# A change to a kernel

A Trainium2 kernel in raw Bass. Each change is traced through the code before it is run; then its result is given, and at the end why.

## The inputs

From the reference program:

~~~python
kernel_name = 'mk_flamingo_gated_d2_seqx_r8_969ed3'
~~~

The reference program's inputs, by name, type and shape:

~~~text
x: float32 [4, 256, 256]
ctx_2048: float32 [4, 512, 256]
mask_BxSxS2_ff0: float32 [4, 256, 512]
g_xattn: float32 [2]
g_ffn: float32 [2]
L0_xattn_wq: float32 [256, 256]
L0_xattn_bq: float32 [256]
L0_xattn_wk: float32 [256, 256]
L0_xattn_bk: float32 [256]
L0_xattn_wv: float32 [256, 256]
L0_xattn_bv: float32 [256]
L0_xattn_wo: float32 [256, 256]
L0_xattn_bo: float32 [256]
L0_ffn_gate_w: float32 [60, 256]
L0_ffn_shared_gate_w: float32 [1, 256]
L0_ffn_w13: float32 [60, 352, 256]
L0_ffn_w2: float32 [60, 256, 176]
L0_ffn_se_gate_up_w: float32 [1408, 256]
L0_ffn_se_down_w: float32 [256, 704]
L1_xattn_decay: float32 []
L1_xattn_W_in: float32 [256, 256]
L1_xattn_b_in: float32 [256]
L1_xattn_W_out: float32 [256, 256]
L1_xattn_b_out: float32 [256]
L1_xattn_gamma: float32 [256]
L1_xattn_beta: float32 [256]
L1_ffn_gate_w: float32 [8, 256]
L1_ffn_router_bias: float32 [8]
L1_ffn_W1: float32 [8, 256, 176]
L1_ffn_W3: float32 [8, 256, 176]
L1_ffn_W2: float32 [8, 176, 256]
L1_ffn_sw1: float32 [352, 256]
L1_ffn_sw3: float32 [352, 256]
L1_ffn_sw2: float32 [256, 352]
~~~

## The kernel

This version passes the check below. Parts that the changes do not touch are left out, as marked.

~~~python
from contextlib import ExitStack
import concourse.bass as bass
from concourse import mybir
P = 128
F32 = mybir.dt.float32
BF16 = mybir.dt.bfloat16
I32 = mybir.dt.int32
U32 = mybir.dt.uint32
ALU = mybir.AluOpType
ACT = mybir.ActivationFunctionType
AX = mybir.AxisListType
B, S, D = 4, 256, 256
L = 512
H, DH = 16, 16
TOK = B * S
NT = TOK // P
CC = D // P
LT = L // P
QT = S // P
HT = NT // 2
MIX = ((0, QT), (QT, HT), (HT, NT))
LN_EPS = 1e-5
Q_EPS = 1e-8
MAGIC = 12582912.0
# ... lines 25 to 30 stand in the diff
    def __init__(self, n, experts, top, shared, own_tiles):
        self.n, self.E, self.K, self.shared = n, experts, top, shared
        self.own = own_tiles
        rounds = -(-((TOK * top - experts) // P + experts) // NB)
        self.main = experts if own_tiles else (rounds - 1) * NB
# ... lines 36 to 46 stand in the diff
ROWS = ("bq", "bv", "bo", "b_out", "gamma", "beta")
NSC = 2 + 2 + 1 + L1.E
class Steps:
    def __init__(self, engine, sem, base=0):
        self.engine, self.sem, self.base, self.n = engine, sem, base, 0
    def add(self, instruction, by=1):
        instruction.then_inc(self.sem, by)
        self.n += by
    def wait(self):
        self.engine.wait_ge(self.sem, self.base + self.n)
    def done(self, instruction):
        self.add(instruction)
        self.wait()
def build(nc, T, out):
    with ExitStack() as ctx:
        def sb(name, shape, dt=F32):
            return ctx.enter_context(nc.sbuf_tensor(name, shape, dt))
# ... lines 64 to 71 stand in the diff
            n = 1
            for m in shape:
                n *= m
            names = "abcd"[:len(shape)]
            v = stage[:, at[0]:at[0] + n].rearrange(f"p ({' '.join(names)}) -> p {' '.join(names)}", **dict(zip(names, shape)))
            at[0] += n
# ... lines 78 to 84 stand in the diff
        codes = sb("codes", [P, 2 * QT, D], BF16)
        codesT = sb("codesT", [P, CC, 2 * QT, P], BF16)
        st = sb("st", [P, NT, 6])
        mv = sb("mv", [P, NT, 2])
        rstd = sb("rstd", [P, NT])
# ... lines 90 to 96 left out
        tg = sb("tg", [P, 4])
        colb = sb("colb", [P, 2, CC])
        ident = sb("ident", [P, P])
        identb = sb("identb", [P, P], BF16)
# ... lines 101 to 107 stand in the diff
        sw = sb("sw", [P, 4])
        rsw = sb("rsw", [P, 4])
        diag = part([4, P])
# ... lines 111 to 114 left out
        q_split = part([QT, 2, D])
# ... lines 116 to 133 left out
        at[0] = 0
# ... lines 135 to 143 left out
        EM, KM = L0.E, L0.K
# ... lines 145 to 153 left out
        idxf = sb("idxf", [P, NT, 8])
        hot = part([NT, KM, EM])
        hot2 = part([NT, KM, EM])
        member = sb("member", [P, NT, EM], BF16)
        iota_e = sb("iota_e", [P, EM])
        iota_v = sb("iota_v", [P, 32])
        cnt = sb("cnt", [P, EM])
        ntile = sb("ntile", [P, EM])
        incl = sb("incl", [P, EM])
        base = sb("base", [P, EM])
        over = sb("over", [P, EM])
        pos = part([NT, EM])
        posb = part([NT, EM])
# ... lines 167 to 188 stand in the diff
        ld_x0, ld_x, ld_small, ld_wqo, ld_wkv = map(sem, ("ld_x0", "ld_x", "ld_small", "ld_wqo", "ld_wkv"))
        ld_ctx, ld_mask = [sem("ld_ctx0"), sem("ld_ctx1")], [sem("ld_mask0"), sem("ld_mask1")]
        zeroed = [sem("zeroed0"), sem("zeroed1")]
        pool_step, dve_step, act_step = sem("pool_step"), sem("dve_step"), sem("act_step")
        consts, pads_ready = sem("consts"), sem("pads_ready")
        rstd_ready = sem("rstd_ready")
        setup_dve, code_t, code_ev = sem("setup_dve"), sem("code_t"), sem("code_ev")
        gates_ready, ctx_seen, q_ready = sem("gates_ready"), sem("ctx_seen"), sem("q_ready")
        var_x, xsrc_ready, scales_x, coded_x = map(sem, ("var_x", "xsrc_ready", "scales_x", "coded_x"))
        scales_o, coded_o, x_updated, var_o = map(sem, ("scales_o", "coded_o", "x_updated", "var_o"))
        score_full, scored, t_full, expd = map(sem, ("score_full", "scored", "t_full", "expd"))
        centred_act, centred_dve, av_done, back_done = map(sem, ("centred_act", "centred_dve", "av_done", "back_done"))
        job_full, job_act, job_dve = sem("job_full"), sem("job_act"), sem("job_dve")
        var_act, sdev_ready, shift_ready, applied = sem("var_act"), sem("sdev_ready"), sem("shift_ready"), sem("applied")
        seq_pe, seq_dve, x3_ready = sem("seq_pe"), sem("seq_dve"), sem("x3_ready")
        passed = sem("passed")
        fs = []
        for y in LAYERS:
            fs.append({k: sem(f"{k}{y.n}") for k in (
# ... lines 208 to 222 stand in the diff
        def bc(ap, axis, n):
            v = ap.unsqueeze(axis)
# ... lines 225 to 232 stand in the diff
        SUBS = QT * 4
        STEPS = B * SUBS
        ON_ACT = 2
        JOBS = [(j, 0) for j in ("k0", "k1", "q", "v0", "qt0", "qt1", "v1")]
# ... lines 237 to 250 left out
        def bank_before(j, b):
            at = done_count(j, b) - 1
            same = [x for x in JOBS[:at] if job_bank(*x) == job_bank(j, b)]
            return same[-1] if same else None
        @block.sync
        def _(sp):
            def load_x_tiles(a, b, signal):
                sp.dma_start(x_sb[:, a:b, :], T["x"][a * P:b * P, :].rearrange("(t p) d -> p t d", p=P)).then_inc(signal, 16)
# ... lines 259 to 262 left out
            def shared_weights(y):
                f = fs[y.n]
                sp.dma_start(sh_in[:, :, 0:2 * y.shared], T[f"sh_in{y.n}"]).then_inc(f["ld_sh"], 16)
                for c, (c0, n) in enumerate(y.chunks):
# ... lines 267 to 275 stand in the diff
            sp.dma_start(w_kv[:], T["w_kv"].rearrange("w (c p) d -> p w c d", p=P)).then_inc(ld_wkv, 16)
            sp.dma_start(scal[:], T["scalars"].rearrange("(o r) -> o r", o=1).to_broadcast([P, NSC])).then_inc(ld_small, 16)
# ... lines 278 to 296 left out
            def experts(y):
# ... lines 298 to 312 left out
                pairs = y.main // 2
# ... lines 314 to 317 left out
                for p in range(PAIRS):
                    own = None if y.own else owners(p)
                    load_w(w13, wi, p, p, "ld_w13_", own)
                    load_w(w2, wo, p, p, "ld_w2_", own)
                sp.wait_ge(f["scattered"], 16 * NT * y.K)
# ... lines 323 to 328 stand in the diff
                    if whole:
                        if not y.own:
                            own = owners(p + PAIRS)
                        sp.wait_ge(f["e_up_full"], p * 2 + 2)
# ... lines 333 to 355 stand in the diff
                        sp.wait_ge(f["y_full"], y.main)
                        for s in range(PAIRS):
                            own = owners(pairs + s)
# ... lines 359 to 372 stand in the diff
                                e = sp.value_load(owner[0:1, bass.ds(v, 1)], min_val=0, max_val=y.E - 1)
                                sp.dma_start(w13[:, 0], wi[bass.ds(e, 1)].rearrange("o p c n -> p (o c) n")).then_inc(f["ox_ld"], 16)
# ... lines 375 to 387 stand in the diff
                sp.dma_start(out[q * S:(q + 1) * S, :].rearrange("(t p) d -> p t d", p=P), x_sb[:, q * QT:(q + 1) * QT, :]).then_inc(stored, 16)
            sp.wait_ge(stored, 16 * B)
        @block.gpsimd
        def _(gp):
            step = Steps(gp, pool_step)
            step.done(gp.memset(zeros[:], 0.0))
            gp.sem_inc(consts, 1)
            step.done(gp.memset(ident[:], 0.0))
            step.done(gp.affine_select(out=ident[:], in_=ident[:], compare_op=ALU.not_equal, fill=1.0, base=0,
                                       pattern=[[-1, P]], channel_multiplier=1))
# ... lines 398 to 400 left out
            step.add(gp.affine_select(out=before[:], in_=ones[:], compare_op=ALU.is_gt, fill=0.0, base=0,
                                      pattern=[[1, P]], channel_multiplier=-1))
# ... lines 403 to 408 stand in the diff
                gp.tensor_tensor(rstd[:, 0:QT], vare[:, 0:QT], mhalf[:, 0:QT], ALU.pow).then_inc(rstd_ready, 1)
            def dispatch(y):
                f = fs[y.n]
                for c, (c0, n) in enumerate(y.chunks):
# ... lines 413 to 420 stand in the diff
                                              in_=xn[:, i, :], in_offset=None).then_inc(f["scattered"], 16)
            def collect(y):
                f = fs[y.n]
# ... lines 424 to 439 stand in the diff
                for i in range(QT):
                    step.add(gp.tensor_scalar(buf[:, i, :], buf[:, i, :], mv[:, at + i, 0:1], rstd[:, at + i:at + i + 1],
                                              ALU.subtract, ALU.mult))
                step.wait()
# ... lines 444 to 454 left out
            def code_x(c):
# ... lines 456 to 459 left out
                gp.sem_inc(coded_x, 1)
            def code_o(c):
# ... lines 462 to 464 left out
                quantise(o_src[:, c % 2], QT)
# ... lines 466 to 472 stand in the diff
                step.done(gp.tensor_tensor(y, y, xq, ALU.add))
                gp.sem_inc(x_updated, 1)
                step.done(gp.tensor_copy(xq, y))
                normalise(y, QT, var_o, c + 1)
                step.done(gp.tensor_copy(xnq, y))
                gp.sem_inc(fs[0]["x_ready"], 1)
            power(var_x, 1)
            gp.wait_ge(setup_dve, X0_CODED)
            gp.wait_ge(ld_x, 16)
# ... lines 482 to 499 left out
        def _(dve):
# ... lines 501 to 510 left out
            def normalise(step, src, dst, n, count):
                dve.wait_ge(rstd_ready, count)
                for i in range(n):
                    step.add(V.tensor_scalar(dst(i), src(i), mv[:, i, 0:1], rstd[:, i:i + 1], ALU.subtract, ALU.mult))
                step.wait()
# ... lines 516 to 588 left out
            def finish(c, nt):
# ... lines 590 to 592 left out
                for cc in range(CC):
                    dst = o_src[:, c % 2, nt, :].rearrange("p (c j r d) -> p c r j d", c=CC, j=4, r=2)[:, cc]
# ... lines 595 to 677 left out
            dve.sem_inc(seq_dve, 1)
            take_output(last, 0)
            step.done(V.tensor_tensor(tmp[:, 0:QT, :], tmp[:, 0:QT, :], bc(R["bo"], 1, QT), ALU.add))
            last_x = x_sb[:, NT - QT:NT, :]
# ... lines 682 to 688 stand in the diff
                step.add(V.tensor_tensor(summary[:, 2 * h:2 * h + 2, :], bank[4 + h][:].rearrange("p (b d) -> p b d", b=2),
                                         bc(R["b_out"], 1, 2), ALU.add))
            step.wait()
            dve.sem_inc(seq_dve, 1)
            def route(y):
                f, E, K = fs[y.n], y.E, y.K
# ... lines 695 to 735 left out
                else:
# ... lines 737 to 739 left out
                    for k in range(K):
                        step.add(V.tensor_reduce(wts[:, :, k], hot2[:, :, k, 0:E], AX.X, ALU.add))
                    step.wait()
                    step.done(V.tensor_tensor(rsm[:], wts[:, :, 0], wts[:, :, 1], ALU.add))
# ... lines 744 to 749 stand in the diff
                ps, pb = pos[:, :, 0:E], posb[:, :, 0:E]
# ... lines 751 to 770 left out
                for k in range(K):
                    step.add(V.tensor_reduce(slotf[:, :, k], hot[:, :, k, 0:E], AX.X, ALU.add))
# ... lines 773 to 781 stand in the diff
            def shared(y):
                f = fs[y.n]
                nch = len(y.chunks)
                dve.wait_ge(f["sh_full"], HT)
# ... lines 786 to 790 left out
            def shared_out(y, tiles):
                f = fs[y.n]
                for t in tiles:
                    dve.wait_ge(f["sh_full"], t + 1)
                    gate = tg[:, 3:4] if y.n else sh_gate_x[:, t:t + 1]
                    V.scalar_tensor_tensor(out=x_sb[:, t, :], in0=bank[4 + t % 2][:, 0:D], scalar=gate, in1=x_sb[:, t, :],
                                           op0=ALU.mult, op1=ALU.add).then_inc(f["sh_free"], 1)
            def experts(y):
                f = fs[y.n]
                def take_x(i, u, first):
                    dve.wait_ge(f["xT2_full"], i + 1)
                    if not first:
                        dve.wait_ge(f["e_up_full"], i - NB + 1)
                    V.tensor_copy(xgT[:, u].rearrange("p c n -> p (c n)"), bank[u % 2][:, 0:2 * P]).then_inc(f["xT2_ev"], 1)
                def gated(i, q, first):
                    dve.wait_ge(f["e_silu"], i + 1)
                    if not first:
                        dve.wait_ge(f["hT_full"], i - 1)
                    V.tensor_tensor(e_h[:, q, :], e_act[:, q, :], bank[2 + q][:, I_EXP:2 * I_EXP], ALU.mult).then_inc(f["e_mul"], 1)
                def take_h(i, q, first):
                    dve.wait_ge(f["hT_full"], i + 1)
# ... lines 812 to 836 stand in the diff
                        for i in range(3):
# ... lines 838 to 846 stand in the diff
                        with dve.Fori(0, y.extra) as v:
                            with dve.If(n > v):
                                dve.wait_ge(f["o_silu"], v + 1)
# ... lines 850 to 866 stand in the diff
                    step.add(V.bn_stats(st[:, i, :], src(i)))
# ... lines 868 to 882 left out
            def mix(q, lo, hi):
                tiles, n = range(lo, hi), hi - lo
                y = tmp[:, lo:hi, :]
                xq = x_sb[:, lo:hi, :]
# ... lines 887 to 901 left out
                step.done(V.scalar_tensor_tensor(out=xq, in0=y, scalar=tg[:, 1:2], in1=xq, op0=ALU.mult, op1=ALU.add))
                deviation(lambda i: x_sb[:, lo + i, :], n)
                for_act(n)
# ... lines 905 to 910 stand in the diff
                    if not y.n:
                        mix(q, lo, hi)
        @block.scalar
        def _(act):
# ... lines 915 to 921 stand in the diff
            step.done(A.activation(krow[:], scal[:, 4:5], ACT.Exp, scale=-1.0))
            act.sem_inc(gates_ready, 1)
            def take_k(b, oc):
                act.wait_ge(job_full, done_count(f"k{oc}", b))
                A.activation(kT[:, b % 2, oc, :], bank[job_bank(f"k{oc}", b)][:], ACT.Identity, bias=colb[:, 0, oc:oc + 1]).then_inc(job_act, 1)
# ... lines 927 to 947 left out
            def exponent(s, j):
# ... lines 949 to 951 left out
                A.activation(pT[:, s % 2, j].rearrange("p t n -> p (t n)"), bank[4 + j % 2][:], ACT.Exp,
                             scale=1.0 if j < ON_ACT else -1.0).then_inc(expd, 1)
# ... lines 954 to 958 left out
            for s in range(STEPS):
                b, k = divmod(s, SUBS)
                more = b + 1 < B
# ... lines 962 to 997 left out
            def shared(y):
                f = fs[y.n]
                nch = len(y.chunks)
                for m in range(2 * nch):
# ... lines 1002 to 1010 left out
                    if m == nch - 1:
                        act.wait_ge(f["mem_ready"], 1)
                        for t in range(NT // 2):
                            act.wait_ge(f["sh_full"], t + 1)
                            if y.n == 0:
                                A.activation(sh_y[:, t, :], bank[4 + t % 2][:, 0:D], ACT.Copy, scale=sh_gate[:, t:t + 1]).then_inc(f["sh_free"], 1)
                            else:
                                A.copy(sh_y[:, t, :], bank[4 + t % 2][:, 0:D]).then_inc(f["sh_free"], 1)
            def experts(y):
                f = fs[y.n]
                def silu(i, q, first):
                    act.wait_ge(f["e_up_full"], i + 1)
                    if not first:
                        act.wait_ge(f["e_mul"], i - 1)
# ... lines 1025 to 1032 stand in the diff
                def one(t, u, rounds, more, first_s, first_y):
                    if more:
                        silu(t + 1, (u + 1) % 2, first_s)
                    take_y(t, u, rounds, first_y)
# ... lines 1037 to 1053 left out
                if y.extra:
                    n = act.value_load(nextra[0:1, 0:1], min_val=0, max_val=y.extra)
                    with act.If(n > 0):
                        with act.Fori(0, y.extra) as v:
                            with act.If(n > v):
                                act.wait_ge(f["o_tfull"], v + 1)
                                A.copy(xgT[:, 0].rearrange("p c n -> p (c n)"), bank[0][:, 0:2 * P]).then_inc(f["o_tev"], 1)
                                act.wait_ge(f["o_up"], v + 1)
# ... lines 1062 to 1072 stand in the diff
                act.wait_ge(var_act, roots[0])
                A.activation(sdev[:, 0:n], vare[:, 0:n], ACT.Sqrt).then_inc(sdev_ready, 1)
# ... lines 1075 to 1081 stand in the diff
                for c in range(CC):
                    act.wait_ge(xT_full, q * CC + c + 1)
                    A.copy(xnT[:, c, q * HT * P:(q + 1) * HT * P], bank[4 + c][:]).then_inc(xT_ev, 1)
# ... lines 1085 to 1094 left out
            for y in LAYERS:
# ... lines 1096 to 1098 left out
                act.wait_ge(fs[y.n]["ld_gate"], 16)
                route(y)
# ... lines 1101 to 1107 stand in the diff
            pe.wait_ge(consts, 2)
            def bank_free(j, b):
# ... lines 1110 to 1112 left out
            def turn_codes(dst, at):
                dst = dst[:].bitcast(BF16)[:, 0:CC * QT * P].rearrange("p (c t n) -> p c t n", c=CC, t=QT)
# ... lines 1115 to 1183 left out
            def scores(s):
# ... lines 1185 to 1188 left out
                for j in range(4):
                    cc, par, _ = head(g, j)
# ... lines 1191 to 1242 left out
            for s in range(STEPS):
                b, k = divmod(s, SUBS)
                more = b + 1 < B
# ... lines 1246 to 1308 left out
            def down_shared(y, tiles):
                f = fs[y.n]
                for t in tiles:
                    if t >= 2:
                        pe.wait_ge(f["sh_free"], t - 1)
                    for c, (c0, n) in enumerate(y.chunks):
                        last = M.matmul(bank[4 + t % 2][:, 0:D], sh_h[0:n, c, t % HT * P:(t % HT + 1) * P], sh_out[0:n, c, :],
                                        start=(c == 0), stop=(c == len(y.chunks) - 1))
                    last.then_inc(f["sh_full"], 1)
            def ffn(y):
# ... lines 1319 to 1335 left out
                for half in range(2):
# ... lines 1337 to 1348 left out
                    if half == 0:
                        pe.wait_ge(f["h_made"], nch)
# ... lines 1351 to 1356 stand in the diff
                    if not first:
# ... lines 1358 to 1360 left out
                    last.then_inc(f["xT2_full"], 1)
# ... lines 1362 to 1391 left out
                def one(t, u, rnd, more, turns, first):
                    if more:
                        up(t + 1, (u + 1) % NB, rnd + (u + 1) // NB, first and t + 1 < 2)
                    down(t, u, rnd, first and t < 2)
                    if turns:
                        turn(t + 3, (u + 3) % NB, rnd + (u + 3) // NB, False)
                    if more:
                        turn_h(t + 1, (u + 1) % NB, first and t + 1 < 2)
# ... lines 1400 to 1417 left out
                if y.extra:
# ... lines 1419 to 1421 left out
                    with pe.If(n > 0):
                        with pe.Fori(0, y.extra) as v:
                            with pe.If(n > v):
# ... lines 1425 to 1428 left out
                                pe.wait_ge(f["o_tev"], v + 1)
                                for c in range(CC):
                                    last = M.matmul(bank[2][:, 0:2 * I_EXP], xgT[:, 0, c, :], w13[:, 0, c, :], start=(c == 0), stop=(c == CC - 1))
                                last.then_inc(f["o_up"], 1)
                                pe.wait_ge(f["o_mul"], v + 1)
                                for c in range(2):
                                    last = M.transpose(bank[4][0:IC, c * P:(c + 1) * P], e_h[:, 0, c * IC:(c + 1) * IC], ident[:])
                                last.then_inc(f["o_hfull"], 1)
                                pe.wait_ge(f["o_hev"], v + 1)
# ... lines 1438 to 1455 stand in the diff
                    if q:
                        pe.wait_ge(xT_ev, c + 1)
                    for i in range(HT):
                        last = M.transpose(bank[4 + c][:, i * P:(i + 1) * P], xn[:, q * HT + i, c * P:(c + 1) * P], ident[:])
                    last.then_inc(xT_full, 1)
# ... lines 1461 to 1473 stand in the diff
    c = np.ascontiguousarray
# ... lines 1475 to 1510 left out
~~~

## The check

Each version is built for the chip and then run in the instruction-level simulator with its race detector on. The run must end, and the outputs must be finite and agree with the reference within bounds. A version can fail by a data race, a semaphore race, a deadlock, NaN or inf, wrong values, a read of memory that it has not written, or a refusal by the build. The simulator fills memory that was never written with NaN and refuses most reads of bytes that still belong to an earlier tile.

## Change 1, to the kernel above

~~~diff
--- before.py
+++ after.py
@@ -25,6 +25,9 @@
 BIG = 3.0e38
 I_EXP = 176
 IC = I_EXP // 2
+XW = D + 8
+FAR = 1048576.0
+NY = 4
 NB = 6
 PAIRS = NB // 2
 class Layer:
@@ -36,11 +39,9 @@
         self.last_round = 0 if own_tiles else NB
         self.extra = (TOK * top - experts) // P if own_tiles else 0
         self.x_tiles = -(-(self.main + self.last_round + self.extra) // B) * B
-        self.y_spare = -(-(self.last_round + self.extra) // B) * B
+        self.y_spare = self.last_round + self.extra
         self.w_inc = 16 if own_tiles else 32
         self.chunks = [(c, min(P, shared - c)) for c in range(0, shared, P)]
-        self.late = {0: (4, 5), 2: (6,), 3: (7,)} if shared > 512 else {0: (4, 5, 6, 7)}
-        self.late = [self.late.get(i, ()) for i in range(TOK // P)]
 L0 = Layer(0, 60, 4, 704, 1)
 L1 = Layer(1, 8, 2, 352, 0)
 LAYERS = (L0, L1)
@@ -64,8 +65,10 @@
         def sem(name):
             return ctx.enter_context(nc.semaphore(name))
         bank = [ctx.enter_context(nc.psum_tensor(f"bank{i}", [P, 512], F32)) for i in range(8)]
-        xg_dram = [nc.dram_tensor(f"sorted_x{y.n}", [y.x_tiles * P, D], F32).ap() for y in LAYERS]
-        y_dram = [nc.dram_tensor(f"expert_y{y.n}", [(y.main + y.y_spare) * P, D], F32).ap() for y in LAYERS]
+        xg_dram = [nc.dram_tensor(f"sorted_x{y.n}", [y.x_tiles * P, XW], F32).ap() for y in LAYERS]
+        y_dram = [nc.dram_tensor(f"token_y{y.n}", [TOK * y.K + 1, D], F32).ap() for y in LAYERS]
+        ye_dram = [nc.dram_tensor(f"extra_y{y.n}", [y.y_spare * P, D], F32).ap() for y in LAYERS]
+        ye_index = [nc.dram_tensor(f"extra_index{y.n}", [P, y.last_round or 1], U32).ap() for y in LAYERS]
         stage = sb("stage", [P, 28160])
         at = [0]
         def part(shape):
@@ -78,7 +81,7 @@
             assert at[0] <= stage.shape[1]
             return v
         x_sb = sb("x_sb", [P, NT, D])
-        xn = sb("xn", [P, NT, D])
+        xn = sb("xn", [P, NT, XW])
         tmp = sb("tmp", [P, NT, D])
         q_src = part([QT, D])
         o_src = part([2, QT, D])
@@ -101,7 +104,7 @@
         ones = sb("ones", [P, P])
         onesb = sb("onesb", [P, P], BF16)
         before = sb("before", [P, P], BF16)
-        zeros = sb("zeros", [P, D])
+        zeros = sb("zeros", [P, XW])
         w_q = part([2, CC, D])
         w_codes = sb("w_codes", [P, 2, CC, D], BF16)
         w_codesT = sb("w_codesT", [P, 2, CC, D], BF16)
@@ -167,22 +170,24 @@
         slotf = sb("slotf", [P, NT, KM])
         slot = sb("slot", [P, NT, KM], U32)
         wts = sb("wts", [P, NT, KM])
-        owner_c = hot2.rearrange("p t k e -> p (t k) e")[0:1]
-        owner_f = sb("owner_f", [1, 32])
+        owner_c = hot2.rearrange("p t k e -> p (t k) e")
+        owner_f = sb("owner_f", [P, 32])
+        extra_rows = hot.rearrange("p t k e -> p (t k e)")[0:1].bitcast(U32)
+        extra_owner = sb("extra_owner", [P, 1])
+        same = sb("same", [P, 2, KM])
+        rank = sb("rank", [P, 2])
+        y_row = sb("y_row", [P, L0.main], U32)
         owner = sb("owner", [1, 32], I32)
         nextra = sb("nextra", [1, 2], I32)
-        xg = part([NB, D])
+        xg = part([NB, XW])
         xgT = part([NB, CC, P])
         w13 = part([NB, CC, 2 * I_EXP])
         w2 = part([NB, 2, D])[0:IC]
         e_act = sb("e_act", [P, 2, I_EXP])
         e_h = sb("e_h", [P, 2, I_EXP])
         e_hT = sb("e_hT", [IC, 2, 2, P])
-        e_y = part([4, D])
-        NG = 4
-        yk = part([NG, D])
-        assert L0.K * NT * P <= NB * CC * 2 * I_EXP
-        diag_w = w13.rearrange("p e c n -> p (e c n)")[:, 0:L0.K * NT * P].rearrange("p (i n) -> p i n", n=P)
+        e_y = part([NY, D])
+        yk = w13.rearrange("p e c n -> p (e c n)")[:, 0:NY * KM * D].rearrange("p (i k d) -> p i k d", i=NY, k=KM)
         sdev = sb("sdev", [P, HT])
         newton = sb("newton", [P, HT])
         shift = sb("shift", [P, HT])
@@ -208,15 +213,14 @@
                 "ld_sh", "ld_gate", "x_ready", "log_full", "log_ev", "r_act", "mem_ready", "pos_full",
                 "slots_ready", "plan_ready", "scattered", "up_full", "up_act", "up_free", "h_made", "sh_full", "sh_free",
                 "xT2_full", "xT2_ev", "e_up_full", "e_silu", "e_mul", "hT_full", "hT_ev", "y_full", "y_ev",
-                "ox_ld", "o_tfull", "o_tev", "o_up", "o_silu", "o_mul", "o_hfull", "o_hev", "o_y", "o_yev", "o_st", "extra_done",
-                "shared_added", "diagonal", "gathered", "combined") if y.extra or k[0:2] not in ("o_", "ox")})
+                "ox_ld", "o_tfull", "o_tev", "o_up", "o_silu", "o_mul", "o_hfull", "o_hev", "o_y", "o_yev", "o_index",
+                "bounced", "even_rows", "odd_rows", "index_ready",
+                "shared_added", "combined") if y.extra or k[0:2] not in ("o_", "ox")})
             for i in range(PAIRS):
                 for k in ("ld_x", "ld_w13_", "ld_w2_"):
                     fs[-1][f"{k}{i}"] = sem(f"{k}{i}_{y.n}")
-            for i in range(2):
-                fs[-1][f"y_st{i}"] = sem(f"y_st{i}_{y.n}")
         xT_full, xT_ev = sem("xT_full"), sem("xT_ev")
-        got = [sem(f"got{i}") for i in range(NG)]
+        y_st, y_ld = [sem(f"y_st{i}") for i in range(NY)], [sem(f"y_ld{i}") for i in range(NY)]
         stored = sem("stored")
         block = ctx.enter_context(nc.Block())
         R = {n: rows[:, i, :] for i, n in enumerate(ROWS)}
@@ -225,8 +229,10 @@
             shape = list(v.shape)
             shape[axis] = n
             return v.to_broadcast(shape)
-        def stores(pairs, q):
-            return (pairs + 1 - q) // 2
+        def stored_before(y, t):
+            return 16 * (((L0.main + NY - 1 - t % NY) // NY if y.n else 0) + t // NY)
+        def rows_loaded(y, i):
+            return 16 * (y.n * NT // NY + i // NY + 1)
         def head(g, j):
             cc, par = divmod(g, 2)
             return cc, par, cc * 8 + 2 * j + par
@@ -267,9 +273,9 @@
                     sp.dma_start(sh_out[0:n, c, :], T[f"sh_out{y.n}"][c0:c0 + n, :]).then_inc(f["ld_sh"], 16)
             def zero_quarter(b):
                 for y in LAYERS:
-                    for d, n in ((xg_dram[y.n], y.x_tiles // B), (y_dram[y.n][y.main * P:, :], y.y_spare // B)):
-                        sp.dma_start(d.rearrange("(p a) d -> p a d", p=P)[:, bass.ds(b * n, n), :],
-                                     bc(zeros[:], 1, n)).then_inc(zeroed[y.n], 16)
+                    n = y.x_tiles // B
+                    sp.dma_start(xg_dram[y.n].rearrange("(p a) d -> p a d", p=P)[:, bass.ds(b * n, n), :],
+                                 bc(zeros[:], 1, n)).then_inc(zeroed[y.n], 16)
             load_x_tiles(0, QT, ld_x0)
             sp.dma_start(w_q[:], T["w_qo"].rearrange("w (c p) d -> p w c d", p=P)).then_inc(ld_wqo, 16)
             load_ctx(0)
@@ -323,6 +329,7 @@
                 for p in range(PAIRS):
                     load_x(p, p)
                 sp.wait_ge(f["xT2_full"], 2)
+                sp.wait_ge(f["index_ready"], 1)
                 load_x(PAIRS, 0)
                 def pair(p, s, whole, more_x):
                     own = None
@@ -333,23 +340,30 @@
                         load_w(w13, wi, p + PAIRS, s, "ld_w13_", own)
                     if more_x:
                         sp.wait_ge(f["xT2_full"], p * 2 + 4)
+                        sp.wait_ge(f["index_ready"], p + 2)
                         load_x(p + PAIRS + 1, (s + 1) % PAIRS)
                     if whole:
                         sp.wait_ge(f["y_full"], p * 2 + 2)
                         load_w(w2, wo, p + PAIRS, s, "ld_w2_", own)
-                def store(p, q):
-                    sp.wait_ge(f["y_ev"], p * 2 + 2)
-                    sp.dma_start(y_dram[y.n][bass.ds(p * 2 * P, 2 * P), :].rearrange("(h p) d -> p h d", p=P),
-                                 e_y[:, 2 * q:2 * q + 2, :]).then_inc(f[f"y_st{q}"], 16)
+                def place(v, n, bounce, tile):
+                    sp.dma_start(extra_rows[:, 0:P * n], ye_index[y.n].rearrange("p n -> (p n)").rearrange("(o r) -> o r", o=1))\
+                      .then_inc(f["bounced"], 16)
+                    sp.wait_ge(f["bounced"], bounce)
+                    with sp.Fori(0, P // 2) as r:
+                        for odd, sem_of in enumerate(("even_rows", "odd_rows")):
+                            for j in range(n):
+                                at = sp.value_load(extra_rows[0:1, bass.ds(r * (2 * n) + (odd * n + j), 1)], min_val=0, max_val=TOK * y.K)
+                                sp.dma_start(y_dram[y.n][bass.ds(at, 1), :], ye_dram[y.n][bass.ds(tile * P + (j * P + odd) + r * 2, 1), :])\
+                                  .then_inc(f[sem_of], 16)
+                    for sem_of in ("even_rows", "odd_rows"):
+                        sp.wait_ge(f[sem_of], v * (P // 2 * 16 * n) + P // 2 * 16 * n)
                 turns = (pairs - PAIRS - 1) // (2 * PAIRS)
                 if turns:
                     with sp.Fori(0, turns) as it:
                         for u in range(2 * PAIRS):
                             pair(it * (2 * PAIRS) + u, u % PAIRS, True, True)
-                            store(it * (2 * PAIRS) + u, u % 2)
                 for p in range(turns * 2 * PAIRS, pairs):
                     pair(p, p % PAIRS, p + PAIRS < pairs, p + PAIRS + 1 < pairs)
-                    store(p, p % 2)
                 if y.last_round:
                     n = sp.value_load(nextra[0:1, 0:1], min_val=0, max_val=y.main + y.last_round)
                     with sp.If(n > y.main):
@@ -359,14 +373,19 @@
                             load_x(pairs + s, s)
                             load_w(w13, wi, pairs + s, s, "ld_w13_", own)
                             load_w(w2, wo, pairs + s, s, "ld_w2_", own)
-                        for p in range(pairs, pairs + PAIRS):
-                            store(p, p % 2)
-                        for q in range(2):
-                            sp.wait_ge(f[f"y_st{q}"], 16 * stores(pairs + PAIRS, q))
+                        for t in range(y.main, y.main + NB):
+                            sp.wait_ge(f["y_ev"], t + 1)
+                            sp.dma_start(ye_dram[y.n][(t - y.main) * P:(t - y.main + 1) * P, :], e_y[:, t % NY, :]).then_inc(y_st[t % NY], 16)
+                        sp.wait_ge(f["index_ready"], pairs + PAIRS)
+                        sp.dma_start(ye_index[y.n], y_row[:, y.main:y.main + NB]).then_inc(f["bounced"], 16)
+                        for t in range(y.main + NB, y.main + NB + NY):
+                            sp.wait_ge(y_st[t % NY], stored_before(y, t))
+                        sp.wait_ge(f["bounced"], 16)
+                        place(0, NB, 32, 0)
                 if y.extra:
                     n = sp.value_load(nextra[0:1, 0:1], min_val=0, max_val=y.extra)
-                    for q in range(2):
-                        sp.wait_ge(f[f"y_st{q}"], 16 * stores(pairs, q))
+                    for t in range(y.main, y.main + NY):
+                        sp.wait_ge(y_st[t % NY], stored_before(y, t))
                     with sp.If(n > 0):
                         with sp.Fori(0, y.extra) as v:
                             with sp.If(n > v):
@@ -375,13 +394,23 @@
                                 sp.dma_start(w2[:, 0], wo[bass.ds(e, 1)].rearrange("o p c n -> p (o c) n")).then_inc(f["ox_ld"], 16)
                                 sp.dma_start(xg[:, 0, :], xg_dram[y.n][bass.ds((v + y.main) * P, P), :]).then_inc(f["ox_ld"], 16)
                                 sp.wait_ge(f["o_yev"], v + 1)
-                                sp.dma_start(y_dram[y.n][bass.ds((v + y.main) * P, P), :], e_y[:, 0, :]).then_inc(f["o_st"], 16)
-                                sp.wait_ge(f["o_st"], v * 16 + 16)
+                                sp.dma_start(ye_dram[y.n][bass.ds(v * P, P), :], e_y[:, 0, :]).then_inc(f["bounced"], 16)
+                                sp.wait_ge(f["o_index"], v * 6 + 6)
+                                sp.dma_start(ye_index[y.n], y_row[:, 0:1]).then_inc(f["bounced"], 16)
+                                sp.wait_ge(f["bounced"], v * 48 + 32)
+                                place(v, 1, v * 48 + 48, v)
                                 sp.sem_inc(passed, 1)
-                sp.sem_inc(f["extra_done"], 1)
+                if y.own:
+                    sp.wait_ge(f["sh_full"], NT)
+                    shared_weights(L1)
+                for t in range(y.main, y.main + NY):
+                    sp.wait_ge(y_st[t % NY], stored_before(y, t))
+                for i in range(NT):
+                    if i >= NY:
+                        sp.wait_ge(f["combined"], i - NY + 1)
+                    sp.dma_start(yk[:, i % NY, 0:y.K, :], y_dram[y.n][i * P * y.K:(i + 1) * P * y.K, :].rearrange("(p k) d -> p k d", k=y.K))\
+                      .then_inc(y_ld[i % NY], 16)
             experts(L0)
-            sp.wait_ge(fs[0]["sh_full"], NT)
-            shared_weights(L1)
             experts(L1)
             for q in range(B):
                 sp.wait_ge(fs[1]["combined"], (q + 1) * QT)
@@ -403,6 +432,7 @@
             step.add(gp.iota(iota_e[:], pattern=[[1, EM]], base=0, channel_multiplier=0, allow_small_or_imprecise_dtypes=True))
             step.add(gp.iota(iota_v[:], pattern=[[1, 32]], base=0, channel_multiplier=0, allow_small_or_imprecise_dtypes=True))
             step.done(gp.memset(mhalf[:], -0.5))
+            step.done(gp.memset(xn[:, :, D:XW], 0.0))
             gp.sem_inc(consts, 1)
             def power(signal, n):
                 gp.wait_ge(signal, n)
@@ -413,8 +443,9 @@
                     gp.wait_ge(f["up_act"], c + 1)
                     gp.wait_ge(f["up_free"], c + 1)
                     gp.tensor_tensor(sh_h[0:n, c, :], sh_act[0:n, c % 2, :], sh_up[0:n, c % 2, :], ALU.mult).then_inc(f["h_made"], 1)
+                step.done(gp.iota(xn[:, :, D], pattern=[[P * y.K, NT]], base=-int(FAR), channel_multiplier=y.K, allow_small_or_imprecise_dtypes=True))
                 gp.wait_ge(f["slots_ready"], 1)
-                gp.wait_ge(zeroed[y.n], 2 * B * 16)
+                gp.wait_ge(zeroed[y.n], B * 16)
                 for i in range(NT):
                     for k in range(y.K):
                         gp.indirect_dma_start(out=xg_dram[y.n][:, :], out_offset=bass.IndirectOffsetOnAxis(slot[:, i, k:k + 1], 0),
@@ -424,16 +455,13 @@
                 gp.wait_ge(f["sh_free"], HT)
                 step.done(gp.tensor_scalar(sh_y[:], sh_y[:], tg[:, 2 + y.n:3 + y.n], None, ALU.mult))
                 gp.tensor_tensor(x_sb[:, 0:HT, :], x_sb[:, 0:HT, :], sh_y[:], ALU.add).then_inc(f["shared_added"], 1)
-                for q in range(2):
-                    gp.wait_ge(f[f"y_st{q}"], 16 * stores(y.main // 2, q))
-                gp.wait_ge(f["extra_done"], 1)
-                for i in range(NT):
-                    for k in range(y.K):
-                        n = i * y.K + k
-                        if n >= NG:
-                            gp.wait_ge(f["gathered"], n - NG + 1)
-                        gp.indirect_dma_start(out=yk[:, n % NG, :], out_offset=None, in_=y_dram[y.n][:, :],
-                                              in_offset=bass.IndirectOffsetOnAxis(slot[:, i, k:k + 1], 0)).then_inc(got[n % NG], 16)
+                for t in range(y.main):
+                    gp.wait_ge(f["index_ready"], t // 2 + 1)
+                    gp.wait_ge(f["y_ev"], t + 1)
+                    gp.indirect_dma_start(out=y_dram[y.n][:, :], out_offset=bass.IndirectOffsetOnAxis(y_row[:, t:t + 1], 0),
+                                          in_=e_y[:, t % NY, :], in_offset=None, bounds_check=TOK * y.K - 1, oob_is_err=False)\
+                      .then_inc(y_st[t % NY], 16)
+                gp.wait_ge(f["scattered"], 16 * NT * y.K)
             def normalise(buf, at, signal, count):
                 gp.wait_ge(signal, count)
                 step.done(gp.tensor_tensor(rstd[:, at:at + QT], vare[:, at:at + QT], mhalf[:, 0:QT], ALU.pow))
@@ -466,7 +494,7 @@
                 gp.sem_inc(coded_o, 1)
             def update(c):
                 y = tmp[:, 4:4 + QT, :]
-                xq, xnq = (v[:, c * QT:(c + 1) * QT, :] for v in (x_sb, xn))
+                xq, xnq = (v[:, c * QT:(c + 1) * QT, 0:D] for v in (x_sb, xn))
                 gp.wait_ge(job_dve, taken_count("op", c))
                 step.done(gp.tensor_tensor(y, y, bc(R["bo"], 1, QT), ALU.add))
                 step.done(gp.tensor_scalar(y, y, tg[:, 0:1], None, ALU.mult))
@@ -682,7 +710,7 @@
             step.done(V.scalar_tensor_tensor(out=last_x, in0=tmp[:, 0:QT, :], scalar=tg[:, 0:1], in1=last_x, op0=ALU.mult, op1=ALU.add))
             dve.wait_ge(xsrc_ready, last)
             moments(lambda i: x_sb[:, NT - QT + i, :], 0, var_o)
-            normalise(step, lambda i: x_sb[:, NT - QT + i, :], lambda i: xn[:, NT - QT + i, :], QT, 2)
+            normalise(step, lambda i: x_sb[:, NT - QT + i, :], lambda i: xn[:, NT - QT + i, 0:D], QT, 2)
             dve.sem_inc(x3_ready, 1)
             dve.wait_ge(seq_pe, 2)
             for h in range(2):
@@ -744,6 +772,8 @@
                     step.done(V.tensor_scalar(rsm[:], rsm[:], 1e-12, None, ALU.max))
                     step.done(V.reciprocal(rsm[:], rsm[:]))
                     step.done(V.tensor_tensor(wts[:, :, 0:K], wts[:, :, 0:K], bc(rsm[:], 2, K), ALU.mult))
+                step.done(V.tensor_scalar(wts[:, :, 0:K], wts[:, :, 0:K], tg[:, 2 + y.n:3 + y.n], None, ALU.mult))
+                step.done(V.tensor_copy(xn[:, :, D + 1:D + 1 + K], idxf[:, :, 0:K]))
                 dve.wait_ge(f["pos_full"], 1)
                 c, n, inc, bs, ov = cnt[:, 0:E], ntile[:, 0:E], incl[:, 0:E], base[:, 0:E], over[:, 0:E]
                 step.add(V.tensor_copy(c, bank[6][:, 0:E]))
@@ -773,9 +803,9 @@
                 step.wait()
                 V.tensor_copy(slot[:, :, 0:K], slotf[:, :, 0:K]).then_inc(f["slots_ready"], 1)
                 NV = y.extra if y.own else y.main + y.last_round
-                step.done(V.tensor_tensor(owner_c[0:1, 0:NV, 0:E], bc(incl[0:1, 0:E], 1, NV), bc(iota_v[0:1, 0:NV], 2, E), ALU.is_le))
-                step.done(V.tensor_reduce(owner_f[0:1, 0:NV], owner_c[0:1, 0:NV, 0:E], AX.X, ALU.add))
-                step.done(V.tensor_scalar(owner_f[0:1, 0:NV], owner_f[0:1, 0:NV], float(E - 1), None, ALU.min))
+                step.done(V.tensor_tensor(owner_c[:, 0:NV, 0:E], bc(incl[:, 0:E], 1, NV), bc(iota_v[:, 0:NV], 2, E), ALU.is_le))
+                step.done(V.tensor_reduce(owner_f[:, 0:NV], owner_c[:, 0:NV, 0:E], AX.X, ALU.add))
+                step.done(V.tensor_scalar(owner_f[:, 0:NV], owner_f[:, 0:NV], float(E - 1), None, ALU.min))
                 step.done(V.tensor_copy(owner[0:1, 0:NV], owner_f[0:1, 0:NV]))
                 step.done(V.tensor_copy(nextra[0:1, 0:1], incl[0:1, E - 1:E]))
                 dve.sem_inc(f["plan_ready"], 1)
@@ -812,25 +842,39 @@
                     if not first:
                         dve.wait_ge(f["y_full"], i - 1)
                     V.tensor_copy(e_hT[:, q].rearrange("p c n -> p (c n)"), bank[4 + q][0:IC, 0:2 * P]).then_inc(f["hT_ev"], 1)
-                def one(t, u, more, turn, first, first_x=False):
+                def rows_of(x, expert, n, dst):
+                    ids, first = x[:, :, D + 1:D + 1 + y.K], x[:, :, D]
+                    eq = same[:, 0:n, 0:y.K]
+                    step.done(V.tensor_tensor(eq, ids, bc(expert, 2, y.K), ALU.is_equal))
+                    step.done(V.tensor_tensor(eq, eq, bc(iota_e[:, 0:y.K], 1, n), ALU.mult))
+                    step.done(V.tensor_reduce(rank[:, 0:n], eq, AX.X, ALU.add))
+                    return V.scalar_tensor_tensor(out=dst, in0=first, scalar=FAR, in1=rank[:, 0:n], op0=ALU.add, op1=ALU.add)
+                def index(p, last=None):
+                    dve.wait_ge(f[f"ld_x{p % PAIRS}"], 16 * (p // PAIRS) + 16)
+                    u = p % PAIRS * 2
+                    expert = (iota_e if y.own else owner_f)[:, 2 * p:2 * p + 2]
+                    made = rows_of(xg[:, u:u + 2, :], expert, 2, rank[:] if last else y_row[:, 2 * p:2 * p + 2])
+                    if last:
+                        step.done(made)
+                        made = V.tensor_scalar(y_row[:, 2 * p:2 * p + 2], rank[:], float(TOK * y.K), None, ALU.min)
+                    made.then_inc(f["index_ready"], 1)
+                def one(t, more, turn, first, first_x=False, last=None):
                     if more:
-                        gated(t + 1, (u + 1) % 2, first)
+                        gated(t + 1, (t + 1) % 2, first)
                     if turn:
-                        take_x(t + 3, (u + 3) % NB, first_x)
+                        take_x(t + 3, (t + 3) % NB, first_x)
                     if more:
-                        take_h(t + 1, (u + 1) % 2, first)
+                        take_h(t + 1, (t + 1) % 2, first)
+                    if turn and t % 2 == 0:
+                        index((t + 3) // 2, last)
                 for i in range(3):
                     take_x(i, i, True)
                 gated(0, 0, True)
                 take_h(0, 0, True)
+                index(0)
                 last = y.main - 1
-                for t in range(NB):
-                    one(t, t, True, True, t < 1, t + 3 < NB)
-                with dve.Fori(1, y.main // NB - 1) as it:
-                    for u in range(NB):
-                        one(it * NB + u, u, True, True, False)
-                for t in range(y.main - NB, y.main):
-                    one(t, t % NB, t + 1 <= last, t + 3 <= last, False)
+                for t in range(y.main):
+                    one(t, t + 1 <= last, t + 3 <= last, t < 1, t + 3 < NB)
                 if y.last_round:
                     n = dve.value_load(nextra[0:1, 0:1], min_val=0, max_val=y.main + y.last_round)
                     with dve.If(n > y.main):
@@ -838,9 +882,10 @@
                             take_x(y.main + i, i, False)
                         gated(y.main, 0, False)
                         take_h(y.main, 0, False)
+                        index(y.main // 2, True)
                         last = y.main + y.last_round - 1
                         for t in range(y.main, last + 1):
-                            one(t, t % NB, t + 1 <= last, t + 3 <= last, False)
+                            one(t, t + 1 <= last, t + 3 <= last, False, last=True)
                 if y.extra:
                     n = dve.value_load(nextra[0:1, 0:1], min_val=0, max_val=y.extra)
                     with dve.If(n > 0):
@@ -850,17 +895,32 @@
                                 V.tensor_tensor(e_h[:, 0, :], e_act[:, 0, :], bank[2][:, I_EXP:2 * I_EXP], ALU.mult).then_inc(f["o_mul"], 1)
                                 dve.wait_ge(f["o_hfull"], v + 1)
                                 V.tensor_copy(e_hT[:, 0].rearrange("p c n -> p (c n)"), bank[4][0:IC, 0:2 * P]).then_inc(f["o_hev"], 1)
+                                V.tensor_copy(extra_owner[:], owner_f[:, bass.ds(v, 1)]).then_inc(f["o_index"], 1)
+                                dve.wait_ge(f["ox_ld"], v * 48 + 48)
+                                dve.wait_ge(f["o_index"], v * 6 + 1)
+                                V.tensor_tensor(same[:, 0:1, :], xg[:, 0:1, D + 1:D + 1 + y.K], bc(extra_owner[:], 2, y.K), ALU.is_equal)\
+                                 .then_inc(f["o_index"], 1)
+                                dve.wait_ge(f["o_index"], v * 6 + 2)
+                                V.tensor_tensor(same[:, 0:1, :], same[:, 0:1, :], bc(iota_e[:, 0:y.K], 1, 1), ALU.mult).then_inc(f["o_index"], 1)
+                                dve.wait_ge(f["o_index"], v * 6 + 3)
+                                V.tensor_reduce(rank[:, 0:1], same[:, 0:1, :], AX.X, ALU.add).then_inc(f["o_index"], 1)
+                                dve.wait_ge(f["o_index"], v * 6 + 4)
+                                V.scalar_tensor_tensor(out=rank[:, 0:1], in0=xg[:, 0, D:D + 1], scalar=FAR, in1=rank[:, 0:1],
+                                                       op0=ALU.add, op1=ALU.add).then_inc(f["o_index"], 1)
+                                dve.wait_ge(f["o_index"], v * 6 + 5)
+                                V.tensor_scalar(y_row[:, 0:1], rank[:, 0:1], float(TOK * y.K), None, ALU.min).then_inc(f["o_index"], 1)
             def combine(y, lo, hi):
                 f = fs[y.n]
                 for i in range(lo, hi):
-                    shared_out(y, y.late[i])
                     if i == 0:
                         dve.wait_ge(f["shared_added"], 1)
-                    if i == HT:
-                        dve.wait_ge(f["sh_free"], NT)
-                    dve.wait_ge(f["gathered"], (i + 1) * y.K)
-                    V.scalar_tensor_tensor(out=x_sb[:, i, :], in0=bank[i % 4][:, 0:D], scalar=tg[:, 2 + y.n:3 + y.n], in1=x_sb[:, i, :],
-                                           op0=ALU.mult, op1=ALU.add).then_inc(f["combined"], 1)
+                    dve.wait_ge(y_ld[i % NY], rows_loaded(y, i))
+                    for k in range(y.K):
+                        made = V.scalar_tensor_tensor(out=x_sb[:, i, :], in0=yk[:, i % NY, k, :], scalar=wts[:, i, k:k + 1], in1=x_sb[:, i, :],
+                                                      op0=ALU.mult, op1=ALU.add)
+                        if k + 1 < y.K:
+                            step.done(made)
+                    made.then_inc(f["combined"], 1)
             roots = [0]
             def deviation(src, n):
                 for i in range(n):
@@ -905,6 +965,7 @@
             for y in LAYERS:
                 route(y)
                 shared(y)
+                shared_out(y, range(HT, NT))
                 experts(y)
                 for q, (lo, hi) in enumerate(MIX):
                     combine(y, lo, hi)
@@ -915,7 +976,7 @@
             A = nc.scalar
             step = Steps(act, act_step)
             act.wait_ge(consts, 2)
-            A.copy(q_split[:].rearrange("p t r d -> p (t r) d"), bc(zeros[:], 1, 2 * QT)).then_inc(pads_ready, 1)
+            A.copy(q_split[:].rearrange("p t r d -> p (t r) d"), bc(zeros[:, 0:D], 1, 2 * QT)).then_inc(pads_ready, 1)
             A.copy(v_sb[:].rearrange("p t h d -> p (t h) d")[:, :, DH:32], bc(ones[:, 0:32 - DH], 1, 2 * LT * H)).then_inc(pads_ready, 1)
             act.wait_ge(ld_small, 48)
             step.add(A.activation(tg[:], scal[:, 0:4], ACT.Tanh))
@@ -1025,8 +1086,8 @@
                     A.activation(e_act[:, q, :], bank[2 + q][:, 0:I_EXP], ACT.Silu).then_inc(f["e_silu"], 1)
                 def take_y(t, u, rounds, first):
                     act.wait_ge(f["y_full"], t + 1)
-                    if not first:
-                        act.wait_ge(f[f"y_st{u // 2 % 2}"], rounds)
+                    if y.n or not first:
+                        act.wait_ge(y_st[u % NY], rounds + stored_before(y, u % NY))
                     A.copy(e_y[:, u % 4, :], bank[6 + u % 2][:, 0:D]).then_inc(f["y_ev"], 1)
                 silu(0, 0, True)
                 last = y.main - 1
@@ -1062,11 +1123,6 @@
                                 A.activation(e_act[:, 0, :], bank[2][:, 0:I_EXP], ACT.Silu).then_inc(f["o_silu"], 1)
                                 act.wait_ge(f["o_y"], v + 1)
                                 A.copy(e_y[:, 0, :], bank[6][:, 0:D]).then_inc(f["o_yev"], 1)
-            def diagonals(y):
-                f = fs[y.n]
-                for n in range(NT * y.K):
-                    i, k = divmod(n, y.K)
-                    A.activation(diag_w[:, n, :], ident[:], ACT.Copy, scale=wts[:, i, k:k + 1]).then_inc(f["diagonal"], 1)
             roots = [0]
             def root(n):
                 roots[0] += 1
@@ -1075,7 +1131,7 @@
             def apply(lo, hi, count, dst, signal):
                 act.wait_ge(shift_ready, count)
                 for i, t in enumerate(range(lo, hi)):
-                    step.add(A.activation(dst[:, t, :], x_sb[:, t, :], ACT.Identity, bias=shift[:, i:i + 1], scale=rstd[:, i:i + 1]))
+                    step.add(A.activation(dst[:, t, 0:D], x_sb[:, t, :], ACT.Identity, bias=shift[:, i:i + 1], scale=rstd[:, i:i + 1]))
                 step.wait()
                 act.sem_inc(signal, 1)
             def take_x(q):
@@ -1101,7 +1157,6 @@
                 shared(y)
                 act.wait_ge(fs[y.n]["plan_ready"], 1)
                 experts(y)
-                diagonals(y)
         @block.tensor
         def _(pe):
             M = nc.tensor
@@ -1351,6 +1406,8 @@
                         down_shared(y, range(HT))
                 pe.wait_ge(f["sh_free"], HT)
                 pe.wait_ge(f["up_free"], 2 * nch)
+                down_shared(y, range(HT, NT))
+                pe.wait_ge(f["sh_free"], NT)
                 def turn(i, u, rnd, first):
                     if u % 2 == 0:
                         pe.wait_ge(f[f"ld_x{u // 2}"], 16 * rnd + 16)
@@ -1438,18 +1495,6 @@
                                 for c in range(2):
                                     last = M.matmul(bank[6][:, 0:D], e_hT[:, 0, c, :], w2[:, 0, c, :], start=(c == 0), stop=(c == 1))
                                 last.then_inc(f["o_y"], 1)
-            def combine(y, q):
-                f = fs[y.n]
-                for i in range(q * HT, (q + 1) * HT):
-                    down_shared(y, y.late[i])
-                    if i >= 4:
-                        pe.wait_ge(f["combined"], i - 3)
-                    for k in range(y.K):
-                        n = i * y.K + k
-                        pe.wait_ge(f["diagonal"], n + 1)
-                        pe.wait_ge(got[n % NG], 16 * ((n + y.n * NT * L0.K) // NG + 1))
-                        M.matmul(bank[i % 4][:, 0:D], diag_w[:, n, :], yk[:, n % NG, :], start=(k == 0), stop=(k == y.K - 1))\
-                         .then_inc(f["gathered"], 1)
             def turn_mixed(q):
                 pe.wait_ge(fs[1]["x_ready"], q + 2)
                 for c in range(CC):
@@ -1461,13 +1506,9 @@
                 pe.wait_ge(xT_ev, (q + 1) * CC)
                 logits_of(L1, range(q * HT, (q + 1) * HT))
             ffn(L0)
-            combine(L0, 0)
-            combine(L0, 1)
             turn_mixed(0)
             turn_mixed(1)
             ffn(L1)
-            for q in range(2):
-                combine(L1, q)
 def layout(i):
     import numpy as np
     a = {k: np.asarray(v) for k, v in i.items()}
~~~

### Trace

1. The hunks in order.
- Constants: `XW = 264`, `FAR = 2^20`, `NY = 4`. `y_spare` is no longer rounded; `late` goes.
- DRAM: `sorted_x` widens to XW. `y_dram` becomes `[TOK*K+1, D]`. `ye_dram` and `ye_index` are new.
- SBUF: `xn`, `zeros` and `xg` widen. `owner_c` and `owner_f` cover all partitions. `extra_rows` lies on `hot`, and `yk` on `w13`. `y_row`, `same`, `rank` and `extra_owner` are new.
- Semaphores: `y_st[4]`, `y_ld[4]`, `bounced`, `even_rows`, `odd_rows`, `index_ready` and `o_index` arrive; `got`, `gathered`, `diagonal`, `o_st` and `extra_done` go.
- SP: one zero DMA per quarter and layer, `index_ready` waits, `place`, `yk` loads.
- GpSimd: tail memset, iota of column D, scatter of `e_y` by `y_row`.
- DVE: scaled `wts`, ids into `xn`, `index`, an unrolled main loop, `combine` on DVE, early `shared_out`.
- ACT: `diagonals` removed, `take_y` waits `y_st`. PE: `combine` removed, the second `down_shared` moved before the turns.

2. Sizes. L0 has main 60 and extra (4096-60)//128 = 31. L1: (2048-8)//128 + 8 = 23, so 4 rounds, main 18, last_round 6. `yk` takes 4*4*256 = 4096 floats per partition and `w13` has 6*2*352 = 4224. `extra_rows` has 1920 words and needs 768. These close.

3. Are all columns of scattered rows written? `gp.memset(xn[:, :, D:XW], 0.0)` writes the tail, then iota writes D and `V.tensor_copy(xn[:, :, D + 1:...])` writes the ids before `slots_ready`. For L1, GpSimd has waited `scattered` at the end of `collect`; DVE is behind `ld_x`, which SP issued after `scattered`. `zeroed` gets one DMA per quarter, 64 in all, as waited. Closed.

4. Row arithmetic. Column D holds token*K - 2^20. Adding FAR gives token*K, then rank k is added; all are exact in fp32. A padding row has D = 0, giving at least 1048576. In the main scatters `bounds_check=TOK*y.K - 1` drops it. In the last round and the extras `ALU.min` turns it into TOK*K, the one spare row.

5. Index counts. `index(0)`, then t = 0, 2, ..., 56 give p = 1..29 for L0. L1 gives p up to 8, and the last round 9, 10, 11. SP's `index_ready` wait of 12 matches. Does `index_ready, p + 2` close a cycle? `index(p+1)` is in `one(2p)`, whose inputs are tiles up to 2p+3, already loaded. No cycle.

6. `y_st`. L0 stores fifteen tiles per slot, 240. L1's `stored_before` adds that 240: t = 18 gives 16*(15+4), matching tiles 2, 6, 10, 14; t = 20 gives 16*(15+5), matching 0 to 16. ACT waits before it refills a slot, so each slot has one store in flight. The exact `rounds` arguments are left out. `y_ld` gives 16 and 32 for L0, then 48 and 64. Reloads wait `combined`. These counts close.

7. Early shared output. PE reads `sh_h` for t = 4..7 after `up_free` reaches 2*nch. The writer of the second half is in omitted lines, as is that of `sh_gate_x`. `sh_free` NT is waited before the turns, so banks 4 and 5 are free and the `x_sb` writes are ordered with `combine` through PE. No fault shown.

8. `yk` against L1 weights: each L1 load follows `owners(p)`, whose plan DVE makes after `combine(L0)`; the body of `owners` is left out. The printed call order supports the ordering.

9. Conditional code and Python counters. Inside `with dve.If(n > y.main)`, `index(..., True)` calls `step.done` four times, three times over. `Steps.add` raises `self.n` by 12 when the code is built. If the branch is skipped, `dve_step` stays 12 short, no Else adds them, and `combine(L1)` calls `step.done(made)` at k = 0, which waits for a value never reached. So L1 with at most 18 tiles hangs.

10. Is the branch skipped? Tiles total the sum of ceil(count/128) over 8 experts for 2048 entries, from 16 to 23. Each expert wastes about half a tile, so about 20 is typical and n > 18 is the likely case. Then the counter is right.

11. `place(0, NB, 32, 0)` in L1: `bounced` goes 16, then 32, as waited. At r = 0, even, j = 0 reads entry 0 and row 0; odd, j = 5 reads entry 11 and source row 5*128+1. At r = 63 the last entry is 63*12+11 = 767. In range. Each trip issues 12 DMAs; each parity adds 64*6*16 = 6144, waited only after the loop.

12. Do two of these DMAs write the same bytes? The last round has 768 rows. With 20 tiles in use, tiles 20 to 23 are all padding, 512 rows. Each has index 2048, so `y_dram[y.n][bass.ds(at, 1), :]` with at = 2048 is written by at least 512 DMAs. Between them there is no wait: the loop holds only `value_load` and `dma_start`, and `even_rows`/`odd_rows` are waited afterwards. The Trainium skill, in its DMA page, says two DMAs on the same engine and queue are not ordered in their writes, and that only the completion semaphore orders them. Row 2048 is never read, so values stay right, but two unordered writes to the same DRAM bytes remain. L0's extras do the same with partly filled tiles.

13. Other new accesses in `place`: `ye_dram` rows are complete through the `y_st` waits (in L0's extras through `bounced`), and main scatters to `y_dram` are complete by the `y_st` waits. Legitimate rows are unique. The extra loop orders `extra_owner`, `same`, `rank` and `y_row` with `o_index` 1 to 6 per trip.

14. Weighing. With n > 18 in L1, the likelier case, `place` holds unordered writes to the spare row, before any output. With n <= 18, the missing 12 increments hang DVE in `combine(L1)`. The first is forecast, with some chance that same-queue writes are accepted as ordered and the version passes.

Verdict before the run: it fails with a data race (chance of passing: 30 in 100).

### Result

The version deadlocked.

~~~text
DeadlockException: Deadlock detected!
simulate(): machine quiescent with 17 timeline(s) still parked — deadlock:
  core 0 I-1357: parked on SemWait { wait: SyncWait { sync_type: semaphore, id: 233, ant_name: Some("combined1"), wait_mode: sem_ge_imm, wait_value: Some(1), wait_reg: None }, receive_overhead_ns: 0 }
  core 0 I-4676: parked on SemWait { wait: SyncWait { sync_type: semaphore, id: 112, ant_name: Some("dve_step"), wait_mode: sem_ge_imm, wait_value: Some(525), wait_reg: None }, receive_overhead_ns: 7 }
  core 0 I-8777: parked on SemWait { wait: SyncWait { sync_type: semaphore, id: 97, ant_name: Some("barrier_Pool_Activation_PE_DVE_SP_release"), wait_mode: sem_ge_imm, wait_value: Some(1), wait_reg: None }, receive_overhead_ns: 4 }
[cut]
~~~

## Trying a fix

Step 9 found it: the wait of I-4676 on `dve_step` for 525 carries the 12 skipped increments, and I-1357 awaits `combined1` at 1. The conditional steps need their own count. L1's `slots_ready` serves: its printed wait for 1 precedes `scattered`, the tile loads and these increments.

~~~diff
--- before.py
+++ after.py
@@ -843,5 +843,6 @@
                         dve.wait_ge(f["y_full"], i - 1)
                     V.tensor_copy(e_hT[:, q].rearrange("p c n -> p (c n)"), bank[4 + q][0:IC, 0:2 * P]).then_inc(f["hT_ev"], 1)
-                def rows_of(x, expert, n, dst):
+                tail = Steps(dve, f["slots_ready"], 1)
+                def rows_of(x, expert, n, dst, step):
                     ids, first = x[:, :, D + 1:D + 1 + y.K], x[:, :, D]
                     eq = same[:, 0:n, 0:y.K]
@@ -851,10 +852,11 @@
                     return V.scalar_tensor_tensor(out=dst, in0=first, scalar=FAR, in1=rank[:, 0:n], op0=ALU.add, op1=ALU.add)
                 def index(p, last=None):
+                    steps = tail if last else step
                     dve.wait_ge(f[f"ld_x{p % PAIRS}"], 16 * (p // PAIRS) + 16)
                     u = p % PAIRS * 2
                     expert = (iota_e if y.own else owner_f)[:, 2 * p:2 * p + 2]
-                    made = rows_of(xg[:, u:u + 2, :], expert, 2, rank[:] if last else y_row[:, 2 * p:2 * p + 2])
+                    made = rows_of(xg[:, u:u + 2, :], expert, 2, rank[:] if last else y_row[:, 2 * p:2 * p + 2], steps)
                     if last:
-                        step.done(made)
+                        steps.done(made)
                         made = V.tensor_scalar(y_row[:, 2 * p:2 * p + 2], rank[:], float(TOK * y.K), None, ALU.min)
                     made.then_inc(f["index_ready"], 1)
~~~

Skipping the branch no longer leaves `dve_step` short, while a taken branch counts `slots_ready` from 1 to 13 with each dependent instruction still waited for. No semaphore or memory is added. An unprinted waiter on `slots_ready` is a small risk. The larger one is a fault in `combine(L1)` or the final stores, which the deadlock may have hidden. The spare-row writes of L1's `place` do not run when the branch is skipped. Chance of passing: 82 in 100.

The patched version passed the check.

The run confirms that moving the conditional steps off `dve_step` ends the deadlock, though the patched version was not run on a chip. The patch cures the fault and gives up no overlap and no part of the change. Since L1's branch was skipped, the 12 increments of `slots_ready` in it and L1's `place` stay unproven. No other printed branch advances a `Steps` count that is waited on outside it.

## Why change 1 failed

The deciding rule comes from the code of `Steps`: `add` raises `self.n` when the kernel is built, while its semaphore rises only if the instruction runs. A `Steps` count waited on after a runtime `If` must therefore have risen, whichever path was taken, by at least what was added at build time for all of them.

Before the change, the printed lines of DVE's last-round branch held only `take_x`, `gated` and `take_h`, none of which touches `step`, and `combine` waited on `gathered`. Skipping the branch left no later wait short. A chip would hang too on a routing that skips the branch: the semaphore never reaches the value.

The trace in hindsight. Step 10 set the right finding of step 9 aside: "about 20 is typical and n > 18 is the likely case". That assumed balanced random routing for one fixed input. The range it derived itself, 16 to 23, includes 16 to 18, and nothing printed placed the input above 18. A fault of control flow that needs only an ordinary value of `n` deserved the first rank.

Step 14 instead ranked first the writes to the spare row from step 12, which in L1 sit behind the same condition that was false. The patched version keeps those lines of `place`. Many DMAs may write row `TOK*y.K` with no wait between them; by the Trainium skill's DMA page, issuing them on one queue does not order their writes, and that row is never read by the `yk` loads. For L1's last round neither run exercised them, and whether L0's extras ran is not shown. How the checker treats such writes there is therefore open, and the pass does not settle it.

To carry over. When a helper that counts increments at build time is called inside a runtime `If`, check that later waits outside still hold when the branch is skipped, and do not dismiss the skipped case by an estimate of the input.
